# A change to a kernel

A Trainium2 kernel in raw Bass. Each change is traced through the code before it is run; then its result is given, and at the end why.

## The inputs

The reference program's inputs, by name, type and shape:

~~~text
L0_attn_a_x: float32 [2, 1024, 128]
L0_attn_a_time_maa_x: float32 [1, 1, 128]
L0_attn_a_time_maa_w: float32 [1, 1, 128]
L0_attn_a_time_maa_k: float32 [1, 1, 128]
L0_attn_a_time_maa_v: float32 [1, 1, 128]
L0_attn_a_time_maa_r: float32 [1, 1, 128]
L0_attn_a_maa_w1: float32 [128, 128]
L0_attn_a_maa_w2: float32 [4, 32, 128]
L0_attn_a_decay_w1: float32 [128, 64]
L0_attn_a_decay_w2: float32 [64, 128]
L0_attn_a_time_decay: float32 [1, 1, 128]
L0_attn_a_time_faaaa: float32 [1, 16, 1, 1, 8]
L0_attn_a_Wr: float32 [128, 128]
L0_attn_a_Wk: float32 [128, 128]
L0_attn_a_Wv: float32 [128, 128]
L0_attn_a_Wo: float32 [128, 128]
L0_attn_a_ln_g: float32 [128]
L0_attn_a_ln_b: float32 [128]
L0_attn_b_w_qkv: float32 [3072, 128]
L0_attn_b_w_out: float32 [128, 1024]
L0_attn_b_b_out: float32 [128]
L0_ffn_gate_w: float32 [128, 32]
L0_ffn_shared_gate_w: float32 [128, 256]
L0_ffn_shared_up_w: float32 [128, 256]
L0_ffn_shared_down_w: float32 [256, 128]
L0_ffn_routed_gate_w: float32 [32, 128, 256]
L0_ffn_routed_up_w: float32 [32, 128, 256]
L0_ffn_routed_down_w: float32 [32, 256, 128]
~~~

## The kernel

This version passes the check below. Parts that the changes do not touch are left out, as marked.

~~~python
from contextlib import ExitStack
import concourse.bass as bass
from concourse import mybir
F32 = mybir.dt.float32
BF16 = mybir.dt.bfloat16
I32 = mybir.dt.int32
U32 = mybir.dt.uint32
ALU = mybir.AluOpType
ACT = mybir.ActivationFunctionType
AX = mybir.AxisListType.X
P = 128
C = 128
BATCH = 2
SEQ = 1024
TOK = BATCH * SEQ
TILES = TOK // P
CHUNK = 512
CT = CHUNK // P
STEPS = TOK // CHUNK
HALVES = SEQ // CHUNK
EPS = 1e-5
ARENA = 23808
BACK_AT = ARENA - TOK
HEADS_A = 16
# ... lines 25 to 28 left out
D_B = 64
# ... lines 30 to 33 left out
EXPERTS = 32
INNER = 256
WROW = 2 * INNER + INNER // P * C
SLOT_ROWS = 32
SLOTS = 96
SIDE = P // SLOT_ROWS
RUNS = SLOTS * SLOT_ROWS // P
ROW = C + 1
ROUNDER = 2.0 ** 23
assert SLOTS >= TOK // SLOT_ROWS + EXPERTS - 1 and RUNS % 8 == 0
CONST = {}
# ... lines 45 to 53 left out
        self.eng, self.sem, self.n, self.moving = eng, sem, 0, 0
# ... lines 55 to 63 left out
def hybrid_block(nc, w, out):
    with ExitStack() as ctx:
# ... lines 66 to 69 left out
        psum = ctx.enter_context(nc.psum_tensor("psum", [P, 8 * 512], F32))
        bank = [psum[:, i * 512:i * 512 + 512] for i in range(8)]
        experts = sb("experts", [P, EXPERTS * WROW])
        x_tok = sb("x_tok", [P, TOK])
        const = sb("const", [P, CONST["pick"][0]])
        vectors = sb("vectors", [P, 9])
        gate_w = sb("gate_w", [P, EXPERTS])
# ... lines 77 to 79 left out
        place_col = sb("place_col", [P, 1])
# ... lines 81 to 87 left out
        arena = sb("arena", [P, ARENA])
        used = [0]
        def carve(n):
            at = used[0]
            used[0] += n
            assert used[0] <= ARENA, used[0]
            return arena[:, at:at + n]
        def constant(name):
            at, width = CONST[name]
            return const[:, at:at + width]
        ident = constant("ident")
# ... lines 99 to 101 left out
        loaded, loaded_later, loaded_turned = sem("loaded"), sem("loaded_later"), sem("loaded_turned")
        loaded_x, loaded_experts = sem("loaded_x"), sem("loaded_experts")
        ids = sem("ids")
        zero_row, zeroed, stored = sem("zero_row"), sem("zeroed"), sem("stored")
        dve_chain, act_chain, pool_chain = sem("dve_chain"), sem("act_chain"), sem("pool_chain")
        ln_var, ln_rstd = sem("ln_var"), sem("ln_rstd")
        def tiles_of(ap):
            return ap.rearrange("p (a b) -> p a b", b=C)
        def over(col):
            return col.unsqueeze(2).to_broadcast([P, CT, C])
        mean, var, rstd = (stat[:, CT * i:CT * i + CT] for i in range(3))
        def norm_first(dve, chain, src, centred, square):
# ... lines 114 to 117 left out
            dve.tensor_scalar(var, var, 1.0 / C, EPS, ALU.mult, ALU.add).then_inc(ln_var, 1)
        def norm_last(dve, centred, target, n):
            dve.wait_ge(ln_rstd, n + 1)
# ... lines 121 to 125 left out
        def norm_power(pool, n, var=var, rstd=rstd):
            pool.wait_ge(ln_var, n + 1)
            pool.tensor_tensor(rstd, var, constant("half")[:, 0:CT], ALU.pow).then_inc(ln_rstd, 1)
# ... lines 129 to 134 left out
        wrkvo = carve(4 * C)
        wv_turned, wo_turned = carve(C), carve(C)
        ln_turned = carve(2)
        a_heads, a_spread, a_rows = carve(P), carve(2 * P), carve(2 * P)
        a_decay = carve(1)
# ... lines 140 to 152 stand in the diff
            "y yt yn yn_t yn_copied o added").split()}
        XT_BANK, MISC, WIDE, YB, OB = bank[0], bank[1], bank[2:6], bank[6], bank[7]
        HALF = N_A // 2
        def after(eng, signal, count):
            if count > 0:
                eng.wait_ge(signal, count)
        def turned(columns):
            return columns.rearrange("p (h q j) -> p j q h", q=2, j=4)
        def a_pe(pe):
            def turn_x(c):
                pe.wait_ge(s["xn"], c + 1)
                pe.wait_ge(s["rows"], 1)
# ... lines 165 to 168 left out
                i.then_inc(s["xt"], 1)
# ... lines 170 to 200 left out
            def spread_rows(c, q):
# ... lines 202 to 208 left out
                for j in range(HALF):
                    rows = slice(32 * j, 32 * j + 32)
# ... lines 211 to 246 left out
            pe.matmul(MISC[:, 0:1], constant("head_ones"), t_decay, start=True, stop=True).then_inc(s["decay_in"], 1)
# ... lines 248 to 252 left out
            for c in range(-2, STEPS + 1):
# ... lines 254 to 260 left out
                    mix_out(c + 1)
                if back:
                    turn_y(c - 1)
                if now:
# ... lines 265 to 270 stand in the diff
                    decay_out(c + 1)
                if now:
# ... lines 273 to 284 stand in the diff
                    turn_x(c + 2)
                if next_:
                    project(c + 1, 2)
                if later_:
# ... lines 289 to 291 left out
        def a_act(act):
            chain = Chain(act, act_chain)
            def norm_x(c):
                act.wait_ge(s["shift"], c + 1)
                after(act, s["xt"], c)
# ... lines 297 to 299 left out
                i.then_inc(s["xn"], 1)
            def copy_x(c):
                x = a_x[c % 2]
                act.wait_ge(s["xt"], c + 1)
# ... lines 304 to 308 left out
                act.activation(x[:, 1:CHUNK + 1], XT_BANK[:, :], ACT.Copy).then_inc(s["xs"], 1)
# ... lines 310 to 313 left out
            def shift_mixed(c):
                act.wait_ge(s["wf"], c + 1)
                after(act, s["proj"], 3 * c)
                for f in (2, 3):
                    act.activation(a_t[f], WIDE[f][:, :], ACT.Identity, bias=(maa_v, maa_r)[f - 2]).then_inc(s["shifted"], 1)
# ... lines 319 to 362 left out
            act.activation(w1_before, w1, ACT.Copy, scale=maa_x).then_inc(s["mixers"], 1)
# ... lines 364 to 374 left out
            act.activation(a_decay[:, 0:1], MISC[:, 0:1], ACT.Copy, scale=1.0 / N_A).then_inc(s["decay_mean"], 1)
            act.wait_ge(s["decay_mean"], 1)
            act.wait_ge(s["rows_in"], 1)
            act.activation(a_rows, XT_BANK[:, 0:2 * P], ACT.Copy).then_inc(s["rows"], 1)
            norm_x(0)
            for c in range(-2, STEPS + 1):
# ... lines 381 to 383 left out
                    copy_y(c - 1)
                if next_:
                    shift_mixed(c + 1)
                if now:
# ... lines 388 to 399 stand in the diff
                if later_:
                    copy_x(c + 2)
                if next_:
                    projected(c + 1, 2)
                if later_:
                    mix(c + 2)
        def a_pool(pool):
            def power(which, c, seen):
                pool.wait_ge(s[("var", "var_y")[which]], seen)
                pool.tensor_tensor(a_rstd[which][c], a_stats[which][c][:, 1:2 * CT:2], constant("half")[:, 0:CT], ALU.pow)\
# ... lines 410 to 416 left out
            def mixed(c, f):
                pool.wait_ge(s["shifted"], 2 * c + f - 1)
                pool.wait_ge(s["xx"], c + 1)
                pool.tensor_tensor(a_t[f], a_t[f], a_xx, ALU.mult).then_inc(s["tv"], 1)
            def products(c):
                pool.wait_ge(s["rkv"], 3 * c + 3)
                after(pool, s["diag_in"], c)
                pool.tensor_tensor(a_ruk, a_r[c % 2], a_k[c % 2], ALU.mult).then_inc(s["ruk"], 1)
            def weigh(c, m):
                pool.wait_ge(s["state"], N_A * c + m + 1)
                after(pool, s["picked"], 2 * c + (m >= HALF))
                pool.tensor_tensor(a_g[m % HALF], a_r[c % 2], a_state[:, m, 0:CHUNK], ALU.mult).then_inc(s["g"], 1)
            def diagonal(c):
                pool.wait_ge(s["diag"], c + 1)
                pool.tensor_tensor(a_diag, a_diag, a_v[c % 2], ALU.mult).then_inc(s["dv"], 1)
# ... lines 432 to 436 left out
            difference(0)
            mixed(0, 2)
            mixed(0, 3)
            difference(1)
# ... lines 441 to 446 stand in the diff
                    weigh(c, 1)
                if next_:
                    mixed(c + 1, 2)
                    mixed(c + 1, 3)
# ... lines 451 to 463 left out
        def a_dve(dve):
            chain = Chain(dve, dve_chain)
            def statistics(which, c):
                src = x_tok[:, c * CHUNK:c * CHUNK + CHUNK] if which == 0 else XT_BANK
# ... lines 468 to 475 left out
                var = a_stats[which][c][:, 1:2 * CT:2]
                dve.tensor_scalar(var, var, EPS, None, ALU.add).then_inc(s[("var", "var_y")[which]], 1)
            def shift(which, c, seen):
# ... lines 479 to 495 left out
            def key_value(c, m):
                if m % HALF == 0:
                    dve.wait_ge(s["rkv"], 3 * c + 2)
                    dve.wait_ge(s["rowed"], 2 * c + m // HALF + 1)
                after(dve, s["state"], N_A * c + m - HALF + 1)
                dve.tensor_tensor(a_kv[m % HALF], a_k[c % 2], WIDE[m % HALF][:, :], ALU.mult).then_inc(s["kv"], 1)
            def scan(c, m):
# ... lines 503 to 505 left out
                dve.tensor_tensor_scan(a_state[:, m, 1:CHUNK + 1], a_d[c % 2], a_kv[m % HALF], a_state[:, m, 0:1],
                                       ALU.mult, ALU.add).then_inc(s["state"], 1)
            def add_output(c):
                dve.wait_ge(s["o"], c + 1)
                chunk = x_tok[:, c * CHUNK:c * CHUNK + CHUNK]
                dve.tensor_tensor(chunk, chunk, OB[:, :], ALU.add).then_inc(s["added"], 1)
# ... lines 512 to 518 left out
            chain(dve.tensor_scalar(by_head(dw2[0:DECAY, :]),
                                    dw2_mean[0:DECAY, 0:HEADS_A].unsqueeze(2).to_broadcast([DECAY, HEADS_A, N_A]),
                                    1.0 / N_A, None, ALU.mult))
            dve.tensor_copy(dw2_mean[0:DECAY, :], dw2[0:DECAY, :]).then_inc(s["weights"], 1)
            for c in (1, 2):
                statistics(0, c)
                shift(0, c, c + 1)
            mixed(0, 0)
            mixed(0, 1)
            dve.reduce_sum(place_col[:, 0:1], constant("later"), AX).then_inc(ids, 1)
            dve.wait_ge(ids, 1)
            chain(dve.tensor_scalar(place_col[:, 0:1], place_col[:, 0:1], -1.0, -1.0, ALU.mult, ALU.add))
            chain(dve.tensor_scalar(spare[:, :], constant("slot_no")[:, 0:RUNS], float(P), float(TOK), ALU.mult, ALU.add))
# ... lines 532 to 543 stand in the diff
                if c == 1:
                    shift(0, 3, 4)
                if now:
                    scan(c, 2)
                if back:
                    statistics(1, c - 1)
                if now:
                    scan(c, 3)
# ... lines 552 to 557 stand in the diff
                    key_value(c, 6)
                    key_value(c, 7)
                    for m in range(HALF, N_A):
# ... lines 561 to 585 stand in the diff
        f_gxt = [carve(P) for _ in range(2)]
        f_sg, f_sh = ([a[:, i * INNER:i * INNER + INNER] for i in range(2)] for a in f_gated)
# ... lines 588 to 624 stand in the diff
            pe.matmul(bank[0][:, :], later_bf, f_one_hot[:, :], start=True, stop=True).then_inc(t["rank"], 1)
            def shared_in(c):
                done(pe, "h", 2 * c)
                for n in (0, 2, 1, 3):
                    pe.matmul(bank[2 + n][:, :], shared_up[:, n * P:n * P + P], f_xt[:, c * CHUNK:c * CHUNK + CHUNK],
                              start=True, stop=True).then_inc(t["shared"], 1)
            def shared_out(c):
                done(pe, "h", 2 * c + 2)
                done(pe, "down", c)
                for i in range(CT):
                    for half in range(2):
                        mm = pe.matmul(bank[6][:, i * C:i * C + C], f_h[half][:, i * P:i * P + P],
                                       shared_down[:, half * C:half * C + C], start=(half == 0), stop=(half == 1))
# ... lines 638 to 643 stand in the diff
            done(pe, "rows", 1)
            pe.wait_ge(loaded_experts, 16 * EXPERT_LOADS)
            expert_at = {}
            def find(s):
                expert_at[s] = pe.value_load(f_slot_at[0:1, SIDE * s:SIDE * s + 1], min_val=0, max_val=(EXPERTS - 1) * WROW)
# ... lines 649 to 651 left out
            def turn_in(s):
                pe.wait_ge(slot_in[s % 8], 16 * (RUNS // 8 * k + s // 8 + 1))
                pe.transpose(bank[s % 2][:, 0:P], f_gx[s % 8][:, 0:C], ident).then_inc(t["gx_t"], 1)
            def gate_up(s):
# ... lines 656 to 659 left out
                for j, weights in enumerate(side_weights(s, 0, 2 * INNER)):
                    rows = slice(SLOT_ROWS * j, SLOT_ROWS * j + SLOT_ROWS)
                    mm = pe.matmul(bank[2 + s % 2][rows, :], f_gxt[s % 2][:, rows], weights, start=True, stop=True)
                mm.then_inc(t["gu"], 1)
            def turn_h(s):
                done(pe, "sh", s + 1)
                for half in range(2):
                    part = slice(half * P, half * P + P)
                    mm = pe.transpose(bank[4 + s % 2][:, part], f_sh[s % 2][:, part], ident)
                mm.then_inc(t["sh_t"], 1)
            def down(s):
                done(pe, "sht", s + 1)
                done(pe, "y_copied", s - 1)
                for half in range(2):
                    for j, weights in enumerate(side_weights(s, 2 * INNER + half * C, C)):
                        rows = slice(half * P + SLOT_ROWS * j, half * P + SLOT_ROWS * j + SLOT_ROWS)
                        mm = pe.matmul(bank[6 + s % 2][SLOT_ROWS * j:SLOT_ROWS * j + SLOT_ROWS, 0:C], f_sht[s % 2][:, rows],
                                       weights, start=(half == 0), stop=(half == 1))
                mm.then_inc(t["y"], 1)
            for s in range(-1, RUNS + 2):
# ... lines 680 to 685 left out
                if 0 <= s - 2:
                    down(s - 2)
                if 0 <= s - 1 < RUNS:
                    turn_h(s - 1)
        def f_act(act, k):
# ... lines 691 to 701 stand in the diff
                    done(act, "h", 2 * (c - 1) + n + 1)
                    act.activation(f_gated[n], bank[2 + n][:, :], ACT.Silu).then_inc(t["gated"], 1)
            def copy_in(s):
                done(act, "gx_t", s + 1)
                done(act, "gu", s - 1)
                act.activation(f_gxt[s % 2], bank[s % 2][:, 0:P], ACT.Copy).then_inc(t["gxt"], 1)
            def gate(s):
                done(act, "gu", s + 1)
                done(act, "sh", s - 1)
                act.activation(f_sg[s % 2], bank[2 + s % 2][:, 0:INNER], ACT.Silu).then_inc(t["sg"], 1)
            def copy_y(s):
                done(act, "y", s + 1)
                after(act, returned[s % 4], 16 * (RUNS // 4 * k + s // 4))
                act.activation(f_gy[s % 4], bank[6 + s % 2][:, 0:C], ACT.Copy).then_inc(t["y_copied"], 1)
            def copy_weights(s):
                done(act, "y", s - 4)
                at = act.value_load(f_slot_at[0:1, SIDE * s + 1:SIDE * s + 2], min_val=0, max_val=(EXPERTS - 1) * WROW)
                act.activation(f_w_act[s % 5], experts[:, bass.ds(at, WROW)], ACT.Copy).then_inc(t["w_act"], 1)
            done(act, "rows", 1)
# ... lines 721 to 723 left out
            for s in range(-1, RUNS + 2):
                if s + 1 < RUNS:
                    copy_in(s + 1)
                if 0 <= s and s + 2 < RUNS:
                    copy_weights(s + 2)
                if 0 <= s < RUNS:
# ... lines 730 to 780 stand in the diff
            chain(dve.tensor_tensor_scan(f_upto, constant("tile_reset"), bank[1][:, :], 0.0, ALU.mult, ALU.add))
            chain(dve.tensor_scalar(f_tiles, by(f_upto)[:, :, TILES - 1], SLOT_ROWS / 2 - 0.5, 1.0 / SLOT_ROWS,
                                    ALU.add, ALU.mult))
            chain(dve.tensor_scalar(f_tiles, f_tiles, ROUNDER, None, ALU.add))
            chain(dve.tensor_scalar(f_tiles, f_tiles, ROUNDER, None, ALU.subtract))
            chain(dve.tensor_tensor_scan(f_upto_slot, f_ones, f_tiles, 0.0, ALU.mult, ALU.add))
            chain(dve.tensor_tensor(f_first, f_upto_slot, f_tiles, ALU.subtract))
            chain(dve.tensor_scalar(f_first, f_first, float(SLOT_ROWS), None, ALU.mult))
            done(dve, "rank", 1)
            chain(dve.tensor_tensor(f_place, f_upto, bank[0][:, :], ALU.add))
            chain(dve.tensor_tensor(by(f_place), by(f_place), spread(f_first), ALU.add))
            chain(dve.tensor_tensor(f_place, f_place, f_one_hot[:, :], ALU.mult))
            chain(dve.reduce_sum(f_place_row, f_place.rearrange("p (e i) -> p i e", e=EXPERTS), AX))
            dve.tensor_copy(f_row[:, :], f_place_row).then_inc(t["placed"], 1)
            def product_shared(c):
                done(dve, "y_shared", c)
                for n in range(2):
                    done(dve, "shared", 4 * c + 2 * n + 2)
                    done(dve, "gated", 2 * c + n + 1)
                    dve.tensor_tensor(f_h[n], f_gated[n], bank[4 + n][:, :], ALU.mult).then_inc(t["h"], 1)
            def add_shared(c):
# ... lines 802 to 814 stand in the diff
                    product_shared(c + 1)
            def product(s):
                done(dve, "sg", s + 1)
                done(dve, "sh_t", s - 1)
                dve.tensor_tensor(f_sh[s % 2], f_sg[s % 2], bank[2 + s % 2][:, INNER:2 * INNER], ALU.mult)\
                   .then_inc(t["sh"], 1)
            def copy_h(s):
                done(dve, "sh_t", s + 1)
                done(dve, "y", s - 1)
                dve.tensor_copy(f_sht[s % 2], bank[4 + s % 2][:, 0:INNER]).then_inc(t["sht"], 1)
            def copy_weights(s):
                done(dve, "y", s - 4)
                at = dve.value_load(f_slot_at[0:1, SIDE * s + 2:SIDE * s + 3], min_val=0, max_val=(EXPERTS - 1) * WROW)
                dve.tensor_copy(f_w_dve[s % 5], experts[:, bass.ds(at, WROW)]).then_inc(t["w_dve"], 1)
# ... lines 829 to 839 left out
            done(dve, "down", STEPS)
        def add_experts(dve, k, c):
            dve.wait_ge(gathered[c], 16 * (k + 1))
            part = slice(c * CHUNK, c * CHUNK + CHUNK)
            return dve.tensor_tensor(x_tok[:, part], x_tok[:, part], f_back[:, part], ALU.add)
        def f_pool(pool, k):
# ... lines 846 to 859 stand in the diff
            for i in range(TILES):
                pool.indirect_dma_start(out=sorted_x[k], out_offset=bass.IndirectOffsetOnAxis(ap=f_row[:, i:i + 1], axis=0),
                                        in_=f_xs[:, i, :], in_offset=None).then_inc(scattered, 16)
            def address(s):
                pool.wait_ge(slot_in[s % 8], 16 * (RUNS // 8 * k + s // 8 + 1))
                pool.tensor_copy(f_to[:, s:s + 1], f_gx[s % 8][:, C:ROW]).then_inc(t["to"], 1)
            for s in range(2):
                address(s)
            for s in range(RUNS):
                if s + 2 < RUNS:
                    address(s + 2)
                done(pool, "to", s + 1)
# ... lines 872 to 874 left out
        def f_sp(sp, k):
            def done(eng, name, count):
                if count > 0:
                    eng.wait_ge(t[name], PER[name] * k + count)
            def weights(s):
                done(sp, "y", s - 5)
                at = sp.value_load(f_slot_at[0:1, SIDE * s + 3:SIDE * s + 4], min_val=0, max_val=(EXPERTS - 1) * WROW)
                sp.dma_start(f_w[s % 6], w["experts"][:, bass.ds(at, WROW)]).then_inc(w_slot[s % 6], 16)
# ... lines 883 to 891 left out
            sp.wait_ge(scattered, 16 * TILES * (k + 1))
# ... lines 893 to 903 left out
        used[0] = 0
# ... lines 905 to 922 left out
        for level in range(1, LEVELS + 1):
            width = TOK // 2 ** level
# ... lines 925 to 941 left out
        S, Y, Z = bank[2:4], bank[4:6], bank[6:8]
# ... lines 943 to 954 left out
        def packed(level, side, dst, b):
# ... lines 956 to 961 left out
            if level < 4:
                pairs = half.rearrange("p r (g two k) -> p r g two k", two=2, k=16)
                to = dst[:, level, :, 0:64] if level == 2 else dst[:, 3, :, 0:32]
# ... lines 965 to 984 left out
        def b_pe(pe):
            def turn_x(c):
                pe.wait_ge(h["xn"], c + 1)
                after(pe, h["x"], c)
                for i in range(CT):
                    mm = pe.transpose(bank[7][:, i * P:i * P + P], b_norm[c][:, i * C:i * C + C], ident)
# ... lines 991 to 1007 left out
            def project_last(n):
                at = n // PAIRS * CHUNK + 3 * P
                bank_free("in", n, 4)
                for which, x in enumerate((b_odd, b_even)):
                    mm = pe.matmul(ring("in", n, 4)[:, which * P:which * P + P], b_w[n % 2][:, which * P:which * P + P],
                                   x[:, at:at + P], start=True, stop=True)
                mm.then_inc(h["proj"], 1)
            def values(n):
                b = n // PAIRS
                for i in range(TILES_B):
# ... lines 1018 to 1021 left out
                    mm = pe.matmul(ring("in", n, 5 + i // 4)[:, i % 4 * P:i % 4 * P + P], x, b_w[n % 2][:, 2 * P:3 * P],
# ... lines 1023 to 1025 left out
            def scores(n, part):
# ... lines 1027 to 1031 left out
                count = part.stop - part.start
                for head in range(2):
                    rows = slice(head * D_B, head * D_B + D_B)
                    mask = mask_bf[rows, rough * 64:rough * 64 + 64].unsqueeze(1).to_broadcast([D_B, count, 64])
                    pe.matmul(S[head][:, 0:64 * count], pair_bf[rows, :], mask, start=True, stop=False)
                for i in range(part.start, part.stop):
                    for r in range(2):
                        for head in range(2):
                            rows = slice(head * D_B, head * D_B + D_B)
                            at = (i - part.start) * 64
                            mm = pe.matmul(S[head][64 * r:64 * r + 64, at:at + 64], qk_block(b_q, i, r)[rows],
                                           qk_block(b_k, i, r)[rows], start=False, stop=(i == part.stop - 1))
                mm.then_inc(h["scored"], 1)
            def weighted(n, part):
# ... lines 1046 to 1051 left out
                for i in range(part.start, part.stop):
                    for head in range(2):
                        for r in range(2):
                            rows, out = slice(64 * r, 64 * r + 64), slice(64 * head, 64 * head + 64)
# ... lines 1056 to 1058 left out
                if not rough:
                    after(pe, h["z_out"], n)
                    for head in range(2):
                        for r in range(2):
                            rows, out = slice(64 * r, 64 * r + 64), slice(64 * head, 64 * head + 64)
                            mm = pe.matmul(Z[r][out], b_ones[rows], b_e[n % 2][rows, head * CHUNK:head * CHUNK + CHUNK],
                                           start=True, stop=False)
                else:
                    for i in range(part.start, part.stop):
                        for head in range(2):
                            for r in range(2):
                                rows, out = slice(64 * r, 64 * r + 64), slice(64 * head, 64 * head + 64)
                                for cols, place in places(r, i):
                                    mm = pe.matmul(place(Z[r][out]), b_ones[rows], e[rows, head, i - part.start, cols],
                                                   start=False, stop=last_place(r, i, cols))
                mm.then_inc(h["summed"], 1)
            def project_out(n):
                pe.wait_ge(h["normed"], n + 1)
                pe.wait_ge(wo_in[n % 2], 16 * (n // 2) + 16)
                for i in range(SEQ // P):
                    if i % 4 == 0:
                        bank_free("out", n, i // 4)
                    mm = pe.matmul(ring("out", n, i // 4)[:, i % 4 * C:i % 4 * C + C], b_yn[:, i * P:i * P + P],
# ... lines 1082 to 1125 left out
        def b_act(act):
# ... lines 1127 to 1142 left out
            def drain(n, j):
                act.wait_ge(h["proj"], IN * n + j + 1)
                src = ring("in", n, j)
                if j < 4:
# ... lines 1147 to 1149 left out
                    act.activation((b_q, b_k)[which][:, part * CHUNK:part * CHUNK + CHUNK], src, ACT.Copy,
                                   scale=(D_B ** -0.5, 1.0)[which]).then_inc(h["drained"], 1)
# ... lines 1152 to 1203 left out
        def b_dve(dve, chain):
            def statistics(c):
# ... lines 1206 to 1212 left out
                var = b_stats[c][:, 1:2 * CT:2]
                dve.tensor_scalar(var, var, EPS, None, ALU.add).then_inc(ln_var, 1)
            def shift(c):
# ... lines 1216 to 1218 left out
            def pool_first(c):
                dve.wait_ge(h["x"], c + 1)
                two = half_columns(b_x, c).rearrange("p i (n two) -> p i n two", two=2)
                to = b_pool[1][:, c * CHUNK // 2:(c + 1) * CHUNK // 2].rearrange("p (i n) -> p i n", i=8)
                dve.tensor_tensor(to, two[:, :, :, 0], two[:, :, :, 1], ALU.add).then_inc(h["pooled"], 1)
            def pool_rest(b):
                for level in range(2, LEVELS + 1):
                    dve.wait_ge(h["pooled"], pooled_up_to(level - 1, b))
                    two = b_pool[level - 1].rearrange("p (b n two) -> p b n two", b=2, two=2)[:, b]
                    to = b_pool[level].rearrange("p (b n) -> p b n", b=2)[:, b]
# ... lines 1229 to 1361 left out
        LOADS, LATER_LOADS, TURNED_LOADS = len(loads), len(later), len(turned_loads)
# ... lines 1363 to 1436 left out
        at, width = CONST[name]
# ... lines 1438 to 1449 left out
    put("tile_start", (P * np.arange(float(TILES)))[None])
# ... lines 1451 to 1461 left out
    col = lambda v: np.ascontiguousarray(v.reshape(C, 1))
# ... lines 1463 to 1494 left out
~~~

## The check

Each version is built for the chip and then run in the instruction-level simulator with its race detector on. The run must end, and the outputs must be finite and agree with the reference within bounds. A version can fail by a data race, a semaphore race, a deadlock, NaN or inf, wrong values, a read of memory that it has not written, or a refusal by the build. The simulator fills memory that was never written with NaN and refuses most reads of bytes that still belong to an earlier tile. The race detector takes semaphore waits and drains, with what follows from them, as order. Queue order serves between TensorE's matmuls and transposes, except in the row-tile case below; on another engine it does not order a compute instruction's write after an earlier compute instruction's read, whatever the distance. It also counts as data races, when nothing orders them, two engines on one PSUM bank and 32-partition quadrant, reads included; two matmuls from different row tiles of one tiling mode into one bank and quadrant; and two Pool instructions in which different Q7 cores both read or both write the same 16 partitions, the cores being counted from each operand's start partition. A wait on an engine's compute instruction covers its earlier compute instructions. Most reads of SBUF or PSUM bytes last written under another tensor's name are refused, padding included.

## Change 1, to the kernel above

~~~diff
--- before.py
+++ after.py
@@ -140,13 +140,16 @@
         a_bn, a_stats = carve(CT * 6), [[carve(2 * CT) for _ in range(STEPS)] for _ in range(2)]
         a_rstd, a_shift = ([[carve(CT) for _ in range(STEPS)] for _ in range(2)] for _ in range(2))
         a_xn, a_yn = carve(CHUNK), carve(CHUNK)
+        F_ROWS_AT, F_SMALL_AT = used[0], ARENA - 400
         a_x = [carve(CHUNK + 1) for _ in range(2)]
         a_xx, a_mix, a_th = carve(CHUNK), carve(CHUNK), carve(CHUNK)
         a_t = [carve(CHUNK) for _ in range(4)]
+        F_ROWS_END = used[0]
         a_d, a_k, a_v, a_r = ([carve(CHUNK) for _ in range(2)] for _ in range(4))
         a_kv, a_g = [carve(CHUNK) for _ in range(4)], [carve(CHUNK) for _ in range(4)]
         a_state = carve(N_A * (CHUNK + 1)).rearrange("p (m t) -> p m t", m=N_A)
         a_ruk, a_diag, a_y, a_ynt = (carve(CHUNK) for _ in range(4))
+        assert used[0] <= F_SMALL_AT, used[0]
         s = {n: sem("a_" + n) for n in (
             "heads weights mixers spread rows_in rows decay_in decay_mean var rstd shift var_y rstd_y shift_y xn xt xs xx "
             "mix_in mix wf tw shifted tv hidden th dlog d proj rkv rowed kv state g picked ruk diag_in diag dv dvacc "
@@ -265,6 +268,8 @@
                     diagonal(c)
                 if next_:
                     decay_hidden(c + 1)
+                if c == STEPS:
+                    front_turn(pe, 0, 1)
                 if now:
                     spread_rows(c, 1)
                 if next_:
@@ -273,12 +278,19 @@
                     pick(c, 0)
                 if back:
                     turn_back(c - 1)
+                if c == STEPS - 1:
+                    front_turn(pe, 0, 0)
+                if c == STEPS:
+                    front_logits(pe, 0, 1)
                 if next_:
                     project(c + 1, 0)
                 if back:
                     if c == 1:
                         pe.wait_ge(loaded_turned, TURNED_LOADS * 16)
                     project_y(c - 1)
+                if c == STEPS - 1:
+                    pe.wait_ge(loaded_later, LATER_LOADS * 16)
+                    front_logits(pe, 0, 0)
                 if next_:
                     project(c + 1, 1)
                 if later_:
@@ -388,12 +400,19 @@
                     copy_diagonal(c)
                 if later_ and c + 2 > 0:
                     norm_x(c + 2)
+                if c == STEPS - 1:
+                    front_norm(act, 0, 0)
+                if c == STEPS:
+                    front_copy(act, 0, 1)
                 if next_:
                     hidden(c + 1)
                     decay(c + 1)
                 if back:
                     norm_y(c - 1)
                     copy_back(c - 1)
+                if c == STEPS - 1:
+                    front_norm(act, 0, 1)
+                    front_copy(act, 0, 0)
                 if next_:
                     projected(c + 1, 0)
                     projected(c + 1, 1)
@@ -441,6 +460,11 @@
             for c in range(STEPS + 1):
                 now, next_, later_ = c < STEPS, c + 1 < STEPS, c + 2 < STEPS
                 back = 1 <= c
+                if c == STEPS - 1:
+                    front_power(pool, 0, 0)
+                    front_power(pool, 0, 1)
+                if c == STEPS:
+                    front_power(pool, 0, 2)
                 if now:
                     products(c)
                     weigh(c, 0)
@@ -532,12 +556,24 @@
             dve.tensor_scalar(spare[:, :], spare[:, :], place_col[:, 0:1], None, ALU.add).then_inc(ids, 1)
             for c in range(STEPS + 1):
                 now, next_, back = c < STEPS, c + 1 < STEPS, 1 <= c
+                if c == STEPS - 1:
+                    dve.wait_ge(s["added"], STEPS - 2)
+                    front_statistics(dve, chain, 0)
+                    front_statistics(dve, chain, 1)
+                if c == STEPS:
+                    route(dve, chain, 0, 0)
                 if now:
                     first_states(c, 0)
                     for m in range(HALF):
                         key_value(c, m)
+                    if c == STEPS - 1:
+                        dve.wait_ge(s["rkv"], 3 * STEPS)
+                        row_ids(dve)
                     scan(c, 0)
                     scan(c, 1)
+                if c == STEPS - 1:
+                    front_shift(dve, 0, 0)
+                    front_shift(dve, 0, 1)
                 if next_:
                     mixed(c + 1, 0)
                     mixed(c + 1, 1)
@@ -552,6 +588,9 @@
                     first_states(c, 1)
                     key_value(c, 4)
                     key_value(c, 5)
+                if c == STEPS:
+                    front_shift(dve, 0, 2)
+                    route(dve, chain, 0, 1)
                 if back:
                     shift(1, c - 1, c)
                 if now:
@@ -561,25 +600,25 @@
                         scan(c, m)
                 if back:
                     add_output(c - 1)
+                if c == STEPS - 1:
+                    dve.wait_ge(s["added"], STEPS - 1)
+                    front_statistics(dve, chain, 2)
                 if c == 0:
                     statistics(0, 3)
             dve.wait_ge(s["added"], STEPS)
             return chain
         used[0] = 0
-        f_xs = carve(TILES * ROW).rearrange("p (i c) -> p i c", c=ROW)
-        f_square = carve(CHUNK)
-        f_xt = carve(TOK)
         f_gated = [carve(CHUNK) for _ in range(2)]
         f_h = [carve(CHUNK) for _ in range(2)]
+        f_upto, f_place = (carve(EXPERTS * TILES) for _ in range(2))
+        f_tiles, f_first, f_upto_slot, f_ones, f_slot_cmp = (carve(EXPERTS) for _ in range(5))
+        f_slot_col, f_slot_row, f_place_row = carve(1), carve(SLOTS), carve(TILES)
+        assert used[0] <= F_ROWS_AT, used[0]
+        used[0] = F_ROWS_AT
+        f_xs = carve(TILES * ROW).rearrange("p (i c) -> p i c", c=ROW)
+        f_xt = carve(TOK)
+        assert used[0] <= F_ROWS_END, used[0]
         f_one_hot = sb("one_hot", [P, EXPERTS * TILES], BF16)
-        f_mean, f_var, f_rstd = (carve(TILES) for _ in range(3))
-        f_best = carve(TILES)
-        f_score = carve(TILES)
-        f_pick = [carve(CT * EXPERTS) for _ in range(2)]
-        f_rank = carve(CT)
-        f_upto, f_place = (carve(EXPERTS * TILES) for _ in range(2))
-        f_tiles, f_first, f_upto_slot, f_ones = (carve(EXPERTS) for _ in range(4))
-        f_slot_row, f_place_row = carve(SLOTS), carve(TILES)
         f_slot_at, f_row = sb("slot_at", [P, SLOTS], I32), sb("row", [P, TILES], U32)
         f_to = sb("to", [P, RUNS], U32)
         f_gx = [carve(ROW) for _ in range(8)]
@@ -588,37 +627,110 @@
         f_sht = [f_h[0][:, i * INNER:i * INNER + INNER] for i in range(2)]
         f_gy = [carve(C) for _ in range(4)]
         f_w = [carve(WROW) for _ in range(6)]
-        f_slot_cmp = arena[:, used[0]:used[0] + SLOTS * EXPERTS]
         f_w_act, f_w_dve = ([carve(WROW) for _ in range(5)] for _ in range(2))
+        assert used[0] <= F_SMALL_AT, used[0]
+        used[0] = F_SMALL_AT
+        f_bn, f_stats = carve(CT * 6), [carve(2 * CT) for _ in range(STEPS)]
+        f_rstd, f_shift = ([carve(CT) for _ in range(STEPS)] for _ in range(2))
+        f_best, f_score, f_rank = carve(TILES), carve(TILES), carve(CT)
+        f_pick = [carve(CT * EXPERTS) for _ in range(2)]
         f_back = arena[:, BACK_AT:ARENA]
         LN_F, LN_B = [0, 2 * STEPS], STEPS
-        signals = ("ids xn xt xt_copied logits best scored scaled counts rank placed rows shared gated h y_shared down "
+        signals = ("ids shift xn xt xt_copied logits best scored scaled counts rank placed slot_col slot_row rows shared gated h y_shared down "
                    "gx_t gxt gu sg sh sh_t sht y y_copied to w_act w_dve").split()
         t = {n: sem("f_" + n) for n in signals}
         PER = {n: RUNS for n in signals}
-        PER.update({n: STEPS for n in "xn xt xt_copied logits best y_shared down".split()})
-        PER.update({n: 1 for n in "ids scored scaled counts rank placed rows".split()})
+        PER.update({n: STEPS for n in "shift xn xt xt_copied logits best scored scaled y_shared down".split()})
+        PER.update({n: 1 for n in "ids counts rank placed slot_col slot_row rows".split()})
         PER.update(shared=4 * STEPS, gated=2 * STEPS, h=2 * STEPS)
         gathered = [sem(f"f_gathered{c}") for c in range(STEPS)]
         scattered, returned = sem("f_scattered"), [sem(f"f_returned{j}") for j in range(4)]
         slot_in, w_slot = [sem(f"f_slot_in{j}") for j in range(8)], [sem(f"f_w_slot{j}") for j in range(6)]
+        def front_done(eng, k, name, count):
+            if count > 0:
+                eng.wait_ge(t[name], PER[name] * k + count)
+        def front_bank(c):
+            return bank[1 + c % 2]
+        def part_of(col, c, width=CT):
+            return col[:, c * width:c * width + width]
+        def front_statistics(dve, chain, c):
+            for i in range(CT):
+                ins = dve.bn_stats(f_bn[:, 6 * i:6 * i + 6], x_tok[:, c * CHUNK + i * C:c * CHUNK + i * C + C])
+            chain(ins)
+            for i in range(CT):
+                ins = dve.bn_aggr(f_stats[c][:, 2 * i:2 * i + 2], f_bn[:, 6 * i:6 * i + 6])
+            chain(ins)
+            var = f_stats[c][:, 1:2 * CT:2]
+            dve.tensor_scalar(var, var, EPS, None, ALU.add).then_inc(ln_var, 1)
+        def front_power(pool, k, c):
+            norm_power(pool, c + LN_F[k], f_stats[c][:, 1:2 * CT:2], f_rstd[c])
+        def front_shift(dve, k, c):
+            dve.wait_ge(ln_rstd, LN_F[k] + c + 1)
+            dve.scalar_tensor_tensor(f_shift[c], f_stats[c][:, 0:2 * CT:2], -1.0, f_rstd[c], ALU.mult, ALU.mult)\
+               .then_inc(t["shift"], 1)
+        def front_norm(act, k, c):
+            front_done(act, k, "shift", c + 1)
+            for i in range(CT):
+                ins = act.activation(f_xs[:, c * CT + i, 0:C], x_tok[:, c * CHUNK + i * C:c * CHUNK + i * C + C],
+                                     ACT.Identity, scale=f_rstd[c][:, i:i + 1], bias=f_shift[c][:, i:i + 1])
+            ins.then_inc(t["xn"], 1)
+        def front_turn(pe, k, c):
+            front_done(pe, k, "xn", c + 1)
+            front_done(pe, k, "best", c - 1)
+            for i in range(CT):
+                mm = pe.transpose(front_bank(c)[:, i * P:i * P + P], f_xs[:, c * CT + i, 0:C], ident)
+            mm.then_inc(t["xt"], 1)
+        def front_copy(act, k, c):
+            front_done(act, k, "xt", c + 1)
+            act.activation(f_xt[:, c * CHUNK:c * CHUNK + CHUNK], front_bank(c)[:, :], ACT.Copy).then_inc(t["xt_copied"], 1)
+        def front_logits(pe, k, c):
+            front_done(pe, k, "xt_copied", c + 1)
+            for i in range(CT):
+                mm = pe.matmul(front_bank(c)[:, i * EXPERTS:i * EXPERTS + EXPERTS],
+                               f_xt[:, c * CHUNK + i * P:c * CHUNK + i * P + P], gate_w[:, :], start=True, stop=True)
+            mm.then_inc(t["logits"], 1)
+        def route(dve, chain, k, c):
+            front_done(dve, k, "logits", c + 1)
+            logit = front_bank(c)[:, 0:CT * EXPERTS].rearrange("p (i e) -> p i e", e=EXPERTS)
+            best = part_of(f_best, c)
+            wide = lambda a: a.unsqueeze(2).to_broadcast([P, CT, EXPERTS])
+            is_best, key = (a.rearrange("p (i e) -> p i e", e=EXPERTS) for a in f_pick)
+            falling = constant("expert_rank").unsqueeze(1).to_broadcast([P, CT, EXPERTS])
+            chain(dve.reduce_max(best, logit, AX))
+            chain(dve.tensor_tensor(is_best, logit, wide(best), ALU.is_ge))
+            chain(dve.tensor_tensor(key, is_best, falling, ALU.mult))
+            chain(dve.reduce_max(f_rank, key, AX))
+            dve.tensor_tensor(
+                f_one_hot[:, :].rearrange("p (e i) -> p i e", e=EXPERTS)[:, c * CT:c * CT + CT, :],
+                falling, wide(f_rank), ALU.is_equal).then_inc(t["best"], 1)
+            front_done(dve, k, "best", c + 1)
+        def front_score(act, k, c):
+            front_done(act, k, "best", c + 1)
+            act.activation(part_of(f_score, c), part_of(f_best, c), ACT.Sigmoid).then_inc(t["scored"], 1)
+        def front_scale(pool, k, c):
+            front_done(pool, k, "xt", c + 1)
+            front_done(pool, k, "scored", c + 1)
+            rows = f_xs[:, c * CT:c * CT + CT, 0:C]
+            pool.tensor_tensor(rows, rows, part_of(f_score, c).unsqueeze(2).to_broadcast([P, CT, C]), ALU.mult)\
+                .then_inc(t["scaled"], 1)
+        def row_ids(dve):
+            dve.tensor_scalar(f_xs[:, :, C], constant("tile_start"), place_col[:, 0:1], None, ALU.add).then_inc(t["ids"], 1)
         def f_pe(pe, k):
             def done(eng, name, count):
                 if count > 0:
                     eng.wait_ge(t[name], PER[name] * k + count)
-            pe.wait_ge(loaded_later, LATER_LOADS * 16)
-            for c in range(STEPS):
-                done(pe, "xn", c + 1)
-                done(pe, "xt_copied", c)
-                for i in range(CT):
-                    mm = pe.transpose(bank[0][:, i * P:i * P + P], f_xs[:, c * CT + i, 0:C], ident)
-                mm.then_inc(t["xt"], 1)
-                done(pe, "xt_copied", c + 1)
-                done(pe, "best", c)
-                for i in range(CT):
-                    mm = pe.matmul(bank[1][:, i * EXPERTS:i * EXPERTS + EXPERTS],
-                                   f_xt[:, c * CHUNK + i * P:c * CHUNK + i * P + P], gate_w[:, :], start=True, stop=True)
-                mm.then_inc(t["logits"], 1)
+            if k == 0:
+                front_turn(pe, k, 2)
+                front_logits(pe, k, 2)
+            else:
+                front_turn(pe, k, 0)
+                front_turn(pe, k, 1)
+                front_logits(pe, k, 0)
+                front_logits(pe, k, 1)
+                front_turn(pe, k, 2)
+                front_logits(pe, k, 2)
+            front_turn(pe, k, 3)
+            front_logits(pe, k, 3)
             done(pe, "best", STEPS)
             pe.wait_ge(zero_row, 2)
             pe.matmul(bank[1][:, :], ones_bf, f_one_hot[:, :], start=True, stop=True).then_inc(t["counts"], 1)
@@ -638,6 +750,9 @@
                 mm.then_inc(t["y_shared"], 1)
             for c in range(STEPS):
                 shared_in(c)
+                if c == 0:
+                    done(pe, "slot_col", 1)
+                    pe.matmul(bank[7][0:1, 0:P], f_slot_col, ident, start=True, stop=True).then_inc(t["slot_row"], 1)
                 shared_out(c)
             done(pe, "placed", 1)
             done(pe, "down", STEPS)
@@ -691,11 +806,25 @@
             def done(eng, name, count):
                 if count > 0:
                     eng.wait_ge(t[name], PER[name] * k + count)
-            for c in range(STEPS):
-                done(act, "xt", c + 1)
-                act.activation(f_xt[:, c * CHUNK:c * CHUNK + CHUNK], bank[0][:, :], ACT.Copy).then_inc(t["xt_copied"], 1)
-            done(act, "best", STEPS)
-            act.activation(f_score, f_best, ACT.Sigmoid).then_inc(t["scored"], 1)
+            if k == 0:
+                front_norm(act, k, 2)
+                front_copy(act, k, 2)
+                front_score(act, k, 0)
+                front_score(act, k, 1)
+                front_norm(act, k, 3)
+            else:
+                front_norm(act, k, 0)
+                front_norm(act, k, 1)
+                front_copy(act, k, 0)
+                front_norm(act, k, 2)
+                front_copy(act, k, 1)
+                front_norm(act, k, 3)
+                front_score(act, k, 0)
+                front_copy(act, k, 2)
+                front_score(act, k, 1)
+            front_copy(act, k, 3)
+            front_score(act, k, 2)
+            front_score(act, k, 3)
             for c in range(STEPS):
                 for n in range(2):
                     done(act, "shared", 4 * c + 2 * n + 1)
@@ -730,51 +859,29 @@
                     gate(s)
                 if 0 <= s - 2:
                     copy_y(s - 2)
-        def part_of(col, c, width=CT):
-            return col[:, c * width:c * width + width]
         def f_dve(dve, chain, k):
             def done(eng, name, count):
                 if count > 0:
                     eng.wait_ge(t[name], PER[name] * k + count)
-            dve.tensor_scalar(f_xs[:, :, C], constant("tile_start"), place_col[:, 0:1], None, ALU.add).then_inc(t["ids"], 1)
+            if k == 0:
+                front_statistics(dve, chain, 3)
+                route(dve, chain, k, 2)
+                front_shift(dve, k, 3)
+            else:
+                front_statistics(dve, chain, 0)
+                front_statistics(dve, chain, 1)
+                front_shift(dve, k, 0)
+                front_statistics(dve, chain, 2)
+                front_shift(dve, k, 1)
+                row_ids(dve)
+                front_statistics(dve, chain, 3)
+                front_shift(dve, k, 2)
+                route(dve, chain, k, 0)
+                front_shift(dve, k, 3)
+                route(dve, chain, k, 1)
+                route(dve, chain, k, 2)
             chain(dve.memset(f_ones, 1.0))
-            def over_tiles(col, c):
-                return part_of(col, c).unsqueeze(2).to_broadcast([P, CT, C])
-            def norm_start(c):
-                src = tiles_of(x_tok[:, c * CHUNK:c * CHUNK + CHUNK])
-                to = f_xs[:, c * CT:c * CT + CT, 0:C]
-                chain(dve.reduce_sum(part_of(f_mean, c), src, AX))
-                chain(dve.scalar_tensor_tensor(to, over_tiles(f_mean, c), -1.0 / C, src, ALU.mult, ALU.add))
-                chain(dve.tensor_tensor(tiles_of(f_square), to, to, ALU.mult))
-                chain(dve.reduce_sum(part_of(f_var, c), tiles_of(f_square), AX))
-                dve.tensor_scalar(part_of(f_var, c), part_of(f_var, c), 1.0 / C, EPS, ALU.mult, ALU.add).then_inc(ln_var, 1)
-            def norm_end(c):
-                to = f_xs[:, c * CT:c * CT + CT, 0:C]
-                dve.wait_ge(ln_rstd, LN_F[k] + c + 1)
-                dve.tensor_tensor(to, to, over_tiles(f_rstd, c), ALU.mult).then_inc(t["xn"], 1)
-            def route(c):
-                done(dve, "logits", c + 1)
-                logit = bank[1][:, 0:CT * EXPERTS].rearrange("p (i e) -> p i e", e=EXPERTS)
-                best = part_of(f_best, c)
-                wide = lambda a: a.unsqueeze(2).to_broadcast([P, CT, EXPERTS])
-                is_best, key = (a.rearrange("p (i e) -> p i e", e=EXPERTS) for a in f_pick)
-                falling = constant("expert_rank").unsqueeze(1).to_broadcast([P, CT, EXPERTS])
-                chain(dve.reduce_max(best, logit, AX))
-                chain(dve.tensor_tensor(is_best, logit, wide(best), ALU.is_ge))
-                chain(dve.tensor_tensor(key, is_best, falling, ALU.mult))
-                chain(dve.reduce_max(f_rank, key, AX))
-                dve.tensor_tensor(
-                    f_one_hot[:, :].rearrange("p (e i) -> p i e", e=EXPERTS)[:, c * CT:c * CT + CT, :],
-                    falling, wide(f_rank), ALU.is_equal).then_inc(t["best"], 1)
-                done(dve, "best", c + 1)
-            for c in range(STEPS + 1):
-                if c < STEPS:
-                    norm_start(c)
-                if c >= 1:
-                    norm_end(c - 1)
-                if c >= 2:
-                    route(c - 2)
-            route(STEPS - 1)
+            route(dve, chain, k, 3)
             by = lambda a: a.rearrange("p (e i) -> p e i", e=EXPERTS)
             spread = lambda a: a.unsqueeze(2).to_broadcast([P, EXPERTS, TILES])
             done(dve, "counts", 1)
@@ -802,13 +909,13 @@
                 chunk = x_tok[:, c * CHUNK:c * CHUNK + CHUNK]
                 done(dve, "y_shared", c + 1)
                 dve.tensor_tensor(chunk, chunk, bank[6][:, :], ALU.add).then_inc(t["down"], 1)
+            chain(dve.tensor_scalar(f_slot_cmp, f_upto_slot, place_col[:, 0:1], None, ALU.is_le))
+            chain(dve.reduce_sum(f_slot_col, f_slot_cmp, AX))
+            dve.tensor_scalar(f_slot_col, f_slot_col, EXPERTS - 1.0, None, ALU.min).then_inc(t["slot_col"], 1)
             product_shared(0)
-            by_slot = f_slot_cmp.rearrange("p (s e) -> p s e", e=EXPERTS)
-            chain(dve.tensor_tensor(by_slot, f_upto_slot.unsqueeze(1).to_broadcast([P, SLOTS, EXPERTS]),
-                                    constant("slot_no").unsqueeze(2).to_broadcast([P, SLOTS, EXPERTS]), ALU.is_le))
-            chain(dve.reduce_sum(f_slot_row, by_slot, AX))
-            chain(dve.tensor_scalar(f_slot_row, f_slot_row, EXPERTS - 1.0, float(WROW), ALU.min, ALU.mult))
-            dve.tensor_copy(f_slot_at[:, :], f_slot_row).then_inc(t["rows"], 1)
+            done(dve, "slot_row", 1)
+            chain(dve.tensor_scalar(f_slot_row[0:1, :], bank[7][0:1, 0:SLOTS], float(WROW), None, ALU.mult))
+            dve.tensor_copy(f_slot_at[0:1, :], f_slot_row[0:1, :]).then_inc(t["rows"], 1)
             for c in range(STEPS):
                 add_shared(c)
                 if c + 1 < STEPS:
@@ -846,14 +953,18 @@
             def done(eng, name, count):
                 if count > 0:
                     eng.wait_ge(t[name], PER[name] * k + count)
-            for c in range(STEPS):
-                norm_power(pool, c + LN_F[k], part_of(f_var, c), part_of(f_rstd, c))
-            done(pool, "xt", STEPS)
-            done(pool, "scored", 1)
-            rows = f_xs[:, :, 0:C]
-            pool.tensor_tensor(rows, rows, f_score.unsqueeze(2).to_broadcast([P, TILES, C]), ALU.mult)\
-                .then_inc(t["scaled"], 1)
-            done(pool, "scaled", 1)
+            if k == 0:
+                front_scale(pool, k, 0)
+                front_scale(pool, k, 1)
+                front_power(pool, k, 3)
+            else:
+                for c in range(STEPS):
+                    front_power(pool, k, c)
+                front_scale(pool, k, 0)
+                front_scale(pool, k, 1)
+            front_scale(pool, k, 2)
+            front_scale(pool, k, 3)
+            done(pool, "scaled", STEPS)
             done(pool, "ids", 1)
             done(pool, "placed", 1)
             pool.wait_ge(zeroed, 64)
~~~

### Trace

1. Hunks in order.
- Arena: `F_ROWS_AT`, `F_ROWS_END` and `F_SMALL_AT` mark places; f_xs and f_xt will lie over a_x, a_xx, a_mix, a_th and a_t.
- a_pe: `front_turn` and `front_logits` for chunks 0 and 1 enter iterations c=3 and c=4 (STEPS = 4), on bank 1 (MISC) and bank 2 (WIDE[0]).
- a_act: `front_norm` and `front_copy` for chunks 0 and 1.
- a_pool: `front_power` 0, 1 at c=3 and 2 at c=4.
- a_dve: `front_statistics`, `row_ids`, `front_shift` and `route`.
- Carves: f_ buffers are reordered, and small ones go to the last 400 columns.
- Front helpers: per-chunk semaphores, with new shift, slot_col and slot_row.
- f_pe, f_act, f_dve and f_pool: the front is split for k=0 and k=1; the slot table goes through a matmul into bank 7.

2. Space. f_xs is 16*129 = 2064 and f_xt is 2048, together 4112. The covered range is 1026 + 1536 + 2048 = 4610, so the second assert holds. The small group is 24 + 32 + 32 + 16 + 16 + 4 + 256 = 380, within 400. The first group is 2048 + 1024 + 160 + 1 + 96 + 16 = 3345, while the printed carves before `F_ROWS_AT` total 2587. The left-out lines 129 to 134 may carve more (w1, dw2 and dw2_mean are defined on no printed line), so that assert cannot be totalled here.

3. Are a_x, a_xx, a_mix, a_th and a_t dead when f_xs is written? `row_ids` stands behind `dve.wait_ge(s["rkv"], 3 * STEPS)`, so rkv is 12, which is `projected(3, 2)`. That follows PE's `project(3, 2)`, the last product of chunk 3; decay_hidden and decay_out come earlier in PE order. `front_shift(dve, 0, 0)` is later on DVE, and `front_norm` waits for shift 1. The same wait therefore carries ACT's writes to f_xs and, through xt, to f_xt.

4. Statistics at DVE c=3: `dve.wait_ge(s["added"], STEPS - 2)` asks for 2, met by add_output(0) and add_output(1) in iterations 1 and 2. f_bn is reused only after `chain(ins)` on bn_aggr. Chunk 2 waits for added 3, right after add_output(2). ln_var then counts 1, 2, 3, and the pool's `front_power` waits for the same values. Nothing is wrong with the counts.

5. Is bank 2 free for `front_turn(pe, 0, 1)` at c=4? It waits for xn 2. In ACT order `front_norm(act, 0, 1)` follows `norm_y(2)`, which needs DVE's `shift(1, 2, 3)`; that stands after key_value(3, 4), the last reader of WIDE[0]. So the bank is free. For bank 1, `decay(3)` precedes `front_norm(act, 0, 0)` on ACT. Which bank turn_back writes is left out, so whether it shares MISC stays open.

6. Does iteration c=3 progress? DVE's front_shift 0 needs ln_rstd 1, from the head of Pool's c=3, which needs only ln_var from the head of DVE's c=3. ACT's front_norm 0 follows. DVE goes on to statistics(1, 2) and shift(1, 2, 3) without waiting for logits. ACT then runs norm_y(2), copy_back(2), front_norm 1 and front_copy 0; PE runs turn_back(2), front_turn 0, project_y(2) and front_logits 0. The logits semaphore reaches 1, and no cycle appears.

7. Iteration c=4 on DVE, in program order with `now` false:
 - `route(dve, chain, 0, 0)`, waiting for logits 1: met.
 - `statistics(1, c - 1)`, which is chunk 3.
 - `front_shift(dve, 0, 2)`, waiting for ln_rstd 3, from the head of Pool's c=4: met.
 - `route(dve, chain, 0, 1)`, whose first line is `front_done(dve, k, "logits", c + 1)`, that is logits >= 2.
 - Only then `shift(1, c - 1, c)`, the y shift of chunk 3.

8. Who makes logits 2? `front_logits` ends in `mm.then_inc(t["logits"], 1)`. The first call is chunk 0 at PE c=3; the second is `front_logits(pe, 0, 1)` at PE c=4. In PE order that c=4 has turn_y(3), `front_turn(pe, 0, 1)`, `turn_back(c - 1)` = turn_back(3), then `front_logits(pe, 0, 1)`. So logits 2 comes after turn_back(3) in PE's queue, and a blocked wait there holds everything behind it.

9. What does turn_back(3) need? Its body is left out, but its place is fixed by the printed names and order. ACT runs `norm_y(c - 1)` then `copy_back(c - 1)`, and the signals run "y yt yn yn_t yn_copied o": turn_back transposes the normalized y and copy_back empties its output. It must wait for yn of chunk 3. norm_y(3) needs shift_y, which the list pairs with rstd_y; DVE's `shift(1, 3, 4)` supplies it, as `shift` feeds norm_x's `act.wait_ge(s["shift"], c + 1)`. No other printed call makes that shift.

10. Could the cycle be broken? DVE stands in route(0, 1) for logits 2; PE stands in turn_back(3) for yn 4; ACT stands in norm_y(3) for the y shift; that shift is queued on DVE behind route(0, 1). front_copy 1 on ACT comes before norm_y(3) and only needs front_turn 1, so xt_copied 2 arrives but does not help: PE is already parked. Each engine's instruction stream runs in order, and the Trainium skill has a semaphore wait held on the sequencer. The later calls front_logits 2 and 3 in f_pe are behind the same PE wait.

11. The rest, briefly. place_col must hold p, as row_ids uses it, so `f_slot_col` counts experts per slot and the [128,1] by identity product gives a [1,128] row in bank 7. DVE reads one PSUM operand there, and `done(pe, "rows", 1)` guards the next bank 7 use. For k=1 every route follows all the shifts its logits need: route 0 needs xt of chunk 0, and logits 2 needs shift 3, issued before it; no cycle there.

12. Weighing: the ring DVE route(0, 1), PE turn_back(3), ACT norm_y(3), DVE shift(1, 3) holds on every schedule, as no timing moves the shift ahead of route. The unseen carves and turn_back's bank are only possibilities. The forecast is a hang in the last iteration of the first phase.

Verdict before the run: it deadlocks (chance of passing: 4 in 100).

### Result

The version deadlocked.

~~~text
DeadlockException: Deadlock detected!
simulate(): machine quiescent with 35 timeline(s) still parked — deadlock:
  core 0 I-1243: parked on SemWait { wait: SyncWait { sync_type: semaphore, id: 157, ant_name: Some("a_yn"), wait_mode: sem_ge_imm, wait_value: Some(4), wait_reg: None }, receive_overhead_ns: 29 }
  core 0 I-6922: parked on SemWait { wait: SyncWait { sync_type: semaphore, id: 128, ant_name: Some("a_shift_y"), wait_mode: sem_ge_imm, wait_value: Some(4), wait_reg: None }, receive_overhead_ns: 4 }
  core 0 I-8991: parked on SemWait { wait: SyncWait { sync_type: semaphore, id: 169, ant_name: Some("f_scored"), wait_mode: sem_ge_imm, wait_value: Some(1), wait_reg: None }, receive_overhead_ns: 35 }
  core 0 I-97: parked on SemWait { wait: SyncWait { sync_type: semaphore, id: 176, ant_name: Some("f_rows"), wait_mode: sem_ge_imm, wait_value: Some(1), wait_reg: None }, receive_overhead_ns: 0 }
[cut]
~~~

## Trying a fix

Step 10 found this ring: `a_yn` 4 is PE's wait for `turn_back(3)`, `a_shift_y` 4 is ACT's for `norm_y(3)`. `f_scored` 1 and `f_rows` 1 are waits downstream. DVE's wait is not shown; the message is cut. One cure is for the shift to precede `route(dve, chain, 0, 1)`.

~~~diff
--- before.py
+++ after.py
@@ -591,7 +591,8 @@
                 if c == STEPS:
                     front_shift(dve, 0, 2)
-                    route(dve, chain, 0, 1)
                 if back:
                     shift(1, c - 1, c)
+                if c == STEPS:
+                    route(dve, chain, 0, 1)
                 if now:
                     key_value(c, 6)
~~~

`shift(1, 3, 4)` now needs only `statistics(1, 3)` and Pool's power, so `norm_y(3)`, `turn_back(3)` and `front_logits(pe, 0, 1)` follow, and `route` gets logits 2. `add_output(3)` still comes after it, and `project_y(3)` does not wait for that route. No count or space changes. The remaining risk is a race or wrong value that the hang hid, such as `turn_back` sharing bank 1; its body is left out. Chance of passing: 82 in 100.

The patched version passed the check.

The pass confirms that `route(dve, chain, 0, 1)` ahead of the y shift closed the ring; the patched version was not run on a chip. This cures the fault and gives up only the chance to route chunk 1 before that shift. By the printed order the route could also stand after `add_output(c - 1)`; that placement was not run. The forecast's "needs only" is too narrow: `route(dve, chain, 0, 0)`, waiting for logits 1, and `front_shift(dve, 0, 2)`, waiting for `ln_rstd` 3, still precede the shift on DVE. The bodies of `shift` and `project_y` are left out, so what the forecast says of their own waits was an inference.

## Why change 1 failed

An engine's stream cannot pass a wait. This follows from the code's order and the skill pages: ScalarE and VectorE queues are strict FIFO, and TensorE pulls only LDWEIGHTS ahead. In the first kernel all routing came after this loop, so DVE had issued every y shift before it first waited for logits. A chip would therefore hang too (not run).

The trace in hindsight. Steps 7 to 10 decided it. The recounted figures hold: 380 and 3345 columns, 4112 against 4610, `rkv` 12, printed carves 2587.

Step 9 inferred the bodies of `turn_back` and `norm_y`, which are left out; the run's two waits at 4 and the repair bear it out. Step 2's open assert is settled by the build reaching the simulator. Step 5's doubt about `turn_back`'s bank is settled for the check by the patched version, which keeps `front_turn(pe, 0, 0)` in its place. Step 11's "must hold p" rests on constants not printed, and was an inference.

To carry over. When work of the next phase is interleaved into a loop over several engines, follow each new wait through the producer's queue: whatever stands ahead of the producer must not need something the waiting engine issues only after that wait.
